# A change to a kernel

A Trainium2 kernel in Tile for eight cores. Each change is traced through the code before it is run; then its result is given, and at the end why.

## The inputs

From the reference program:

~~~python
kernel_name = 'mk_seq_postln_d1_jaxref_r8_398a40'
~~~

The reference program's inputs, by name, type and shape, before any split over the cores:

~~~text
L0_attn_x: bfloat16 [2, 1024, 128]
L0_attn_wq: bfloat16 [128, 128]
L0_attn_wk: bfloat16 [128, 128]
L0_attn_wv: bfloat16 [128, 128]
L0_attn_wgq: bfloat16 [128, 64]
L0_attn_wgk: bfloat16 [128, 64]
L0_attn_wgv: bfloat16 [128, 64]
L0_attn_r_out_w: bfloat16 [64, 128]
L0_attn_gate_local_w: bfloat16 [16, 8]
L0_attn_gate_remote_w: bfloat16 [16, 8]
L0_attn_w_out: bfloat16 [128, 128]
L0_ffn_w1_w: bfloat16 [512, 128]
L0_ffn_w1_s: bfloat16 [512]
L0_ffn_w2_w: bfloat16 [512, 128]
L0_ffn_w2_s: bfloat16 [512]
L0_ffn_h1_w: bfloat16 [512, 512]
L0_ffn_h1_s: bfloat16 [512]
L0_ffn_h2_w: bfloat16 [512, 512]
L0_ffn_h2_s: bfloat16 [512]
L0_ffn_w3_w: bfloat16 [128, 512]
L0_ffn_w3_s: bfloat16 [128]
~~~

## The kernel

This version passes the check below.

~~~python
import numpy as np
import ml_dtypes
from concourse import bass, mybir
from concourse.replica_groups import get_cc_xor_peer_info
BF = mybir.dt.bfloat16
F32 = mybir.dt.float32
ACT = mybir.ActivationFunctionType
OP = mybir.AluOpType
NEG = -1.0e30
EPS = 1e-5
SC = 1.0 / float(np.sqrt(8.0))
def input_shard_spec():
    return {"L0_attn_x": ("core_a", None, None)}
def _tables():
    p = np.arange(128)
    a = {}
    a["ident"] = np.eye(128, dtype=np.float32)
    key = (p % 32)[:, None]
    q = np.arange(32)[None, :]
    prev = np.where(key > q, 0.0, NEG)
    own = np.where(key <= q, 0.0, NEG)
    pat = np.concatenate([prev, own], 1)
    first = np.concatenate([np.full_like(prev, NEG), own], 1)
    a["mask"] = np.concatenate([first, pat], 1)
    a["hm"] = (((p // 8) % 4)[:, None] == np.arange(4)[None, :]).astype(np.float32)
    a["hm8"] = ((p // 8)[:, None] == np.arange(8)[None, :]) / 16.0
    lat = np.zeros((16, 4, 128), np.float32)
    for c in range(4):
        for g in range(16):
            lat[g, c, :] = np.where((p % 64) > 16 * c + g, NEG, 0.0)
    a["lat"] = lat.reshape(16, 512)
    qg = np.zeros((16, 256), np.float32)
    for g in range(16):
        qg[g, 16 * g : 16 * g + 16] = 1.0
    a["qg"] = qg
    d = np.arange(128)
    a["vm"] = (((d // 8) % 4)[None, :] == (p // 32)[:, None]).astype(np.float32)
    a["bd"] = ((d // 8)[None, :] == (p // 8)[:, None]).astype(np.float32)
    d64 = np.arange(64)
    gv = np.zeros((128, 4, 64), np.float32)
    for hp in range(4):
        gv[:, hp, :] = (d64 // 8)[None, :] == (2 * hp + p // 64)[:, None]
    a["gv"] = gv.reshape(128, 256) / 16.0
    def pack(names):
        off, o, cols = {}, 0, []
        for n in names:
            w = a[n].shape[1]
            off[n] = (o, w)
            o += w
            cols.append(a[n])
        return np.ascontiguousarray(np.concatenate(cols, 1)).astype(ml_dtypes.bfloat16), off
    return pack(["ident", "mask", "hm", "hm8"]), pack(["vm", "bd", "gv"]), pack(["lat"]), qg.astype(ml_dtypes.bfloat16)
def kernel(tc, ins, outs):
    nc = tc.nc
    out = outs[0]
    ET = mybir.EngineType
    i_ = {k.replace("L0_attn_", "").replace("L0_ffn_", ""): v[tuple([slice(None)] * len(v.shape))] for k, v in ins.items()}
    x = i_["x"]
    (ca_np, ca_off), (cb_np, cb_off), (cl_np, cl_off), qg_np = _tables()
    ca_dram = nc.inline_tensor(ca_np, name="const_a")
    cb_dram = nc.inline_tensor(cb_np, name="const_b")
    cl_dram = nc.inline_tensor(cl_np, name="const_l")
    qg_dram = nc.inline_tensor(qg_np, name="const_q")
    WA, WB = ca_np.shape[1], cb_np.shape[1]
    with tc.manual_schedule(), tc.sbuf_pool(name="sb", bufs=1) as sb, tc.psum_pool(name="ps", bufs=1) as ps:
        tiles = {}
        def T(name, shape, dt=BF):
            if name not in tiles:
                tiles[name] = sb.tile(shape, dt, name=name)
            return tiles[name]
        bank = [ps.tile([128, 512], F32, name=f"bank{k}") for k in range(8)]
        every = T("every", [128, 7, 256])
        xall = T("xall", [128, 1056])
        xT = T("xT", [128, 288])
        cl = T("cl", [80, 512])
        gqT = T("gqT", [80, 256])
        gkx = T("gkx", [80, 4, 2, 64])
        ca = T("ca", [128, WA])
        cb = T("cb", [128, WB])
        wq, wk, wv = (T(n, [128, 128]) for n in ("wq", "wk", "wv"))
        wgq, wgk, wgv = (T(n, [128, 64]) for n in ("wgq", "wgk", "wgv"))
        r_out = T("r_out", [64, 128])
        w_out = T("w_out", [128, 128])
        gcol = T("gcol", [128, 2, 1])
        w1T, w2T = (T(n, [128, 1, 512]) for n in ("w1T", "w2T"))
        h1T, h2T = (T(n, [128, 4, 512]) for n in ("h1T", "h2T"))
        w3T = T("w3T", [128, 4, 128])
        s_bf = T("s_bf", [128, 4, 4])
        s3 = T("s3", [128, 128])
        warm = T("warm", [128, 512])
        Vm = T("Vm", [128, 9, 128])
        eps = T("eps", [128, 1], F32)
        tiny = T("tiny", [128, 1], F32)
        nc.sync.dma_start(out=ca[:], in_=ca_dram[:, :])
        nc.sync.dma_start_transpose(out=xall[:, 32:1056].rearrange("p (o t) -> p o t", o=1), in_=x[0])
        nc.gpsimd.dma_start(out=wk[:], in_=i_["wk"])
        nc.gpsimd.dma_start(out=wq[:], in_=i_["wq"])
        nc.gpsimd.dma_start(out=wgq[:], in_=i_["wgq"])
        nc.vector.memset(warm[:], 0.0)
        nc.scalar.preload_act_table_set("natural_log_exp_and_others")
        nc.scalar.activation(out=tiny[:], in_=warm[:, 0:1], func=ACT.Exp)
        nc.sync.dma_start(out=wv[:], in_=i_["wv"])
        nc.scalar.dma_start(out=cb[:], in_=cb_dram[:, :])
        nc.scalar.dma_start(out=wgk[:], in_=i_["wgk"])
        nc.scalar.dma_start(out=wgv[:], in_=i_["wgv"])
        nc.sync.dma_start(out=cl[64:80, :], in_=cl_dram[:, :])
        nc.scalar.dma_start(out=gqT[64:80, :], in_=qg_dram[:, :])
        with nc.allow_non_contiguous_dma(reason="per-partition scalars"):
            for k, n in enumerate(["gate_local_w", "gate_remote_w"]):
                nc.gpsimd.dma_start(out=gcol[:, k, :], in_=i_[n].rearrange("h (d o) -> (h d) o", o=1))
        nc.sync.dma_start_transpose(out=w1T[:], in_=i_["w1_w"])
        nc.sync.dma_start_transpose(out=w2T[:], in_=i_["w2_w"])
        nc.sync.dma_start_transpose(out=h1T[:], in_=i_["h1_w"])
        nc.sync.dma_start_transpose(out=h2T[:], in_=i_["h2_w"])
        nc.sync.dma_start_transpose(out=w3T[:], in_=i_["w3_w"])
        def A(n):
            o, w = ca_off[n]
            return ca[:, o : o + w]
        def B(n):
            o, w = cb_off[n]
            return cb[:, o : o + w]
        ident = A("ident")
        vmask = B("vm")
        gvmask = B("gv").rearrange("p (h d) -> p h d", d=64)
        def mm(o, lhsT, rhs, start=False, stop=True, **kw):
            nc.tensor.matmul(o, lhsT=lhsT, rhs=rhs, start=start, stop=stop, skip_group_check=True, **kw)
        def spin(b, n, w=512):
            for _ in range(n):
                mm(bank[b][:, 512 - w : 512], warm[:, 0:128], warm[:, 0:w], start=True)
        c_dve = nc.vector.partition_id() % 4
        nc.vector.memset(xall[:, 0:32], 0.0)
        nc.vector.memset(Vm[:], 0.0)
        nc.vector.memset(eps[:], EPS)
        nc.vector.memset(every[:], 0.0)
        chk = T("chk", [128, 512], F32)
        nc.vector.memset(chk[64:128, 256:512], 0.0)
        hm = T("hm", [128, 4], F32)
        mask0 = T("mask0", [128, 64])
        gcf = T("gcf", [128, 2], F32)
        wgb = T("wgb", [128, 2, 128])
        s_f = T("s_f", [128, 4, 4], F32)
        w3s = T("w3s", [128, 4, 128])
        gcat = T("gcat", [128, 4, 128])
        pooled = T("pooled", [128, 2, 64])
        tree = xall[:, 32:1056].rearrange("p (n j) -> p n j", j=16)
        for w in (8, 4, 2):
            nxt = T(f"tree{w}", [128, 64, w], F32)
            nc.gpsimd.tensor_tensor(out=nxt[:], in0=tree[:, :, 0:w], in1=tree[:, :, w : 2 * w], op=OP.add)
            tree = nxt
        nc.gpsimd.tensor_tensor(
            out=pooled[:], in0=tree[:, :, 0].unsqueeze(1).to_broadcast([128, 2, 64]),
            in1=tree[:, :, 1].unsqueeze(1).to_broadcast([128, 2, 64]), op=OP.add,
        )
        nc.gpsimd.tensor_copy(out=gcf[:], in_=gcol[:, :, 0])
        for k in range(2):
            nc.gpsimd.tensor_scalar(out=wgb[:, k, :], in0=B("bd"), scalar1=gcf[:, k : k + 1], scalar2=None, op0=OP.mult)
        nc.gpsimd.tensor_scalar(out=gcat[:, :, 64:128], in0=gvmask, scalar1=16.0, scalar2=None, op0=OP.mult)
        nc.gpsimd.dma_start(out=r_out[:], in_=i_["r_out_w"])
        nc.gpsimd.dma_start(out=w_out[:], in_=i_["w_out"])
        with nc.allow_non_contiguous_dma(reason="per-partition scales"):
            for k, n in enumerate(["w1_s", "w2_s", "h1_s", "h2_s"]):
                nc.gpsimd.dma_start(out=s_bf[:, k, :], in_=i_[n].rearrange("(c p) -> p c", p=128))
        nc.gpsimd.dma_start(out=s3[:], in_=i_["w3_s"].rearrange("(o d) -> o d", o=1).to_broadcast([128, 128]))
        nc.gpsimd.tensor_copy(out=s_f[:], in_=s_bf[:])
        for k in range(4):
            nc.gpsimd.tensor_tensor(out=w3s[:, k, :], in0=w3T[:, k, :], in1=s3[:], op=OP.mult)
        nc.vector.tensor_copy(out=xT[:], in_=xall[:, bass.ds(c_dve * 256, 288)])
        nc.vector.tensor_copy(out=hm[:], in_=A("hm"))
        o0, _ = ca_off["mask"]
        nc.vector.tensor_copy(out=mask0[:], in_=ca[:, bass.ds((c_dve + 3) // 4 * 64 + o0, 64)])
        xo = xT[:, 32:288]
        spin(7, 4)
        Qp, Kp, GQp = bank[7][:, 0:256], bank[4:6], bank[7][0:64, 256:512]
        S = bank[0:4]
        def mask_init(r):
            mm(
                S[r][:, 64:512].rearrange("p (b w) -> p b w", w=64), ident,
                A("mask")[:, 64:128].unsqueeze(1).to_broadcast([128, 7, 64]), start=True, stop=False,
            )
        def score(r):
            for kb in range(-1, 8):
                lo = max(0, 64 * kb + 32)
                hi = min(512, 64 * kb + 96)
                q0, q1 = max(0, 32 * kb), min(256, 32 * kb + 64)
                mm(S[r][:, lo:hi], Km[32 * r : 32 * r + 32, kb + 1, :, :], qT[32 * r : 32 * r + 32, q0:q1])
        for r in range(4):
            mask_init(r)
        for k in range(2):
            mm(Kp[k][:, 0:288], wk[:], xT[:], start=True)
        mm(Qp, wq[:], xo, start=True)
        mm(GQp, wgq[:], xo)
        for r in range(4):
            mm(S[r][:, 0:64], ident, mask0[:], stop=False)
        Km = T("Km", [128, 9, 4, 32])
        qT = T("qT", [128, 256])
        kv = [k[:, 0:288].rearrange("p (b w) -> p b w", w=32) for k in Kp]
        km = []
        for h in range(2):
            km.append(nc.scalar.activation(out=Km[:, :, h, :], in_=kv[0], func=ACT.Copy, scale=hm[:, h : h + 1]))
        for h in range(2, 4):
            k = nc.vector.tensor_scalar(out=Km[:, :, h, :], in0=kv[1], scalar1=hm[:, h : h + 1], scalar2=None, op0=OP.mult)
            for o in km[:2]:
                tc.declare_no_dep(k.ins, o.ins, reason="disjoint head columns of Km")
        nc.scalar.activation(out=qT[:], in_=Qp, func=ACT.Copy)
        nc.scalar.activation(out=gqT[0:64, :], in_=GQp, func=ACT.Copy)
        PG = bank[4]
        Vb = [PG[:, 192:480], bank[6][:, 0:288]]
        wvv = wv[:].rearrange("p (r h d) -> p r h d", r=4, h=4)
        for heads in ((1, 2, 3), (0,)):
            for kb in range(9):
                for h in heads:
                    mm(
                        Vb[min(h, 1)][32 * h : 32 * h + 32, 32 * kb : 32 * kb + 32].rearrange("p (r d) -> p r d", d=8),
                        xT[:, 32 * kb : 32 * kb + 32], wvv[:, :, h, :], start=True, tile_position=(0, 32 * h),
                    )
        vc = []
        for h in range(4):
            p0 = 32 * h
            dst = Vm[p0 : p0 + 32].rearrange("p k (r c) -> p (k r) c", c=32)[:, :, 8 * h : 8 * h + 8]
            src = Vb[min(h, 1)][p0 : p0 + 32].rearrange("p (k d) -> p k d", d=8)
            if h < 1:
                vc.append(nc.scalar.activation(out=dst, in_=src, func=ACT.Copy))
            else:
                v = nc.vector.tensor_copy(out=dst, in_=src)
                for o in vc:
                    tc.declare_no_dep(v.ins, o.ins, reason="different partitions of Vm")
        nc.vector.tensor_copy(
            out=gkx[64:80].rearrange("p h a n -> p h (a n)"),
            in_=cl[64:80, bass.ds(c_dve * 128, 128)].unsqueeze(1).to_broadcast([16, 4, 128]),
        )
        PT = [T(f"PT{r}", [128, 512]) for r in range(4)]
        PR = [T(f"PR{g}", [128, 2, 256]) for g in range(2)]
        ez = T("ez", [128, 512], F32)
        for r in range(3):
            score(r)
        mm(PG[:, 128:192], pooled[:].rearrange("p a n -> p (a n)"), wgv[:], start=True)
        mm(PG[0:64, 64:128], wgk[:], pooled[:, 0, :])
        score(3)
        nc.vector.tensor_tensor(
            out=gkx[0:64].rearrange("p h a n -> p (h a) n"), in0=PG[0:64, 64:128].unsqueeze(1).to_broadcast([64, 8, 64]),
            in1=A("hm8")[0:64, :].unsqueeze(2).to_broadcast([64, 8, 64]), op=OP.mult,
        )
        nc.vector.tensor_tensor(
            out=gcat[:, :, 0:64], in0=PG[:, 128:192].unsqueeze(1).to_broadcast([128, 4, 64]), in1=gvmask, op=OP.mult,
        )
        onesbd = vmask[:, 0:32]
        OD = bank[6]
        def attend(r):
            P = PT[r]
            o = OD[32 * r : 32 * r + 32, 0:256]
            dn = OD[32 * r : 32 * r + 32, 256:512]
            for kb in (0, 2, 4, 6, -1, 1, 3, 5, 7):
                lo = max(0, 64 * kb + 32)
                hi = min(512, 64 * kb + 96)
                q0, q1 = max(0, 32 * kb), min(256, 32 * kb + 64)
                mm(o[:, q0:q1], Vm[:, kb + 1, 32 * r : 32 * r + 32], P[:, lo:hi], start=(kb == 0), stop=(kb % 2 != 0), tile_position=(0, 32 * r))
            Pv = P[:].rearrange("p (b w) -> p b w", w=64)
            dv = dn.rearrange("p (b w) -> p b w", w=32)
            mm(dv, onesbd, Pv[:, :, 32:64], stop=False, tile_position=(0, 32 * r))
            mm(dv, onesbd, Pv[:, :, 0:32], tile_position=(0, 32 * r))
        for r in range(4):
            nc.scalar.activation(out=PT[r][:], in_=S[r][:], func=ACT.Exp, scale=SC)
        Zp = bank[7]
        attend(0)
        for k in range(2):
            mm(Zp[:, 256 * k : 256 * k + 256], wgb[:, k, :], qT[:], start=(k == 0))
        nc.scalar.activation(out=ez[:], in_=Zp[:], func=ACT.Exp, scale=-1.0)
        Sr = bank[0:2]
        def remote_scores():
            for hp in range(4):
                g, pp = hp // 2, hp % 2
                mm(Sr[g][:, 256 * pp : 256 * pp + 256], gkx[:, hp].rearrange("p a n -> p (a n)"), gqT[:], start=(pp == 0))
        remote_scores()
        for g in range(2):
            nc.scalar.activation(out=PR[g][:].rearrange("p a q -> p (a q)"), in_=Sr[g][:], func=ACT.Exp, scale=SC)
        attend(1)
        nc.vector.tensor_scalar(out=ez[:], in0=ez[:], scalar1=1.0e18, scalar2=1.0, op0=OP.min, op1=OP.add)
        attend(2)
        attend(3)
        RD = bank[5]
        def remote_sums():
            for hp in range(4):
                mm(RD[:, 0:256], gcat[:, hp, :], PR[hp // 2][:, hp % 2, :], start=(hp == 0), stop=(hp == 3))
        remote_sums()
        def layernorm(src, nm, dt):
            st = T("st" + nm, [128, 2, 6], F32)
            mv = T("mv" + nm, [128, 2, 2], F32)
            rs = T("rs" + nm, [128, 2], F32)
            ys = T("ys" + nm, [128, 2, 128], dt)
            for t in range(2):
                nc.vector.bn_stats(out=st[:, t, :], in_=src[t])
            for t in range(2):
                nc.vector.bn_aggr(out=mv[:, t, :], in_=st[:, t, :])
            nc.scalar.activation(out=rs[:], in_=mv[:, :, 1], func=ACT.Ln, bias=eps[:])
            nc.scalar.activation(out=rs[:], in_=rs[:], func=ACT.Exp, scale=-0.5)
            for t in range(2):
                nc.vector.tensor_scalar(
                    out=ys[:, t, :], in0=src[t],
                    scalar1=mv[:, t, 0:1], scalar2=None, op0=OP.subtract,
                )
            return ys, rs
        def dense_gelu(src, wT, k, nm, banks, last=False):
            dst = [T(f"{nm}{c}", [128, 256]) for c in range(4)]
            order = [(c, j) for j in range(4) for c in range(3)] + [(3, j) for j in range(4)]
            for c, j in order:
                mm(bank[banks + c][:, 0:256], wT[:, j, 128 * c : 128 * c + 128], src[j][:], start=(j == 0), stop=(j == 3))
            for c in range(4):
                w = 128 if last and c == 3 else 256
                for o in range(0, 256, w):
                    nc.scalar.activation(out=dst[c][:, o : o + w], in_=bank[banks + c][:, o : o + w], func=ACT.Gelu, scale=s_f[:, k, c : c + 1])
            return dst
        okm = T("okm", [128, 1])
        onecol = T("onecol", [128, 1])
        flag = T("flag", [1, 1], mybir.dt.int32)
        nc.vector.memset(onecol[:], 1.0)
        def guard_flag():
            sq = T("sq", [128, 512], F32)
            ok = T("ok", [128, 512])
            nc.vector.tensor_tensor(out=sq[:], in0=chk[:], in1=chk[:], op=OP.mult)
            nc.vector.tensor_scalar(out=ok[:], in0=sq[:], scalar1=1600.0, scalar2=None, op0=OP.is_le)
            nc.vector.tensor_reduce(out=okm[:], in_=ok[:], axis=mybir.AxisListType.X, op=OP.min)
        def finish_attention(spins):
            lz = T("lz", [128, 512], F32)
            ld = T("ld", [128, 256], F32)
            lnd, lnr = chk[:, 0:256], chk[0:64, 256:512]
            lr = T("lr", [64, 256], F32)
            nc.scalar.activation(out=lz[:], in_=ez[:], func=ACT.Ln)
            nc.scalar.activation(out=lnd, in_=OD[:, 256:512], func=ACT.Ln)
            nc.scalar.activation(out=lnr, in_=RD[64:128, 0:256], func=ACT.Ln)
            nc.vector.tensor_tensor(out=ld[:], in0=lnd, in1=lz[:, 0:256], op=OP.add)
            nc.scalar.activation(out=lr[:], in_=lnr, func=ACT.Exp, scale=-1.0)
            nc.scalar.activation(out=lz[:, 256:512], in_=lz[:, 256:512], func=ACT.Exp, scale=-1.0)
            nc.scalar.activation(out=ld[:], in_=ld[:], func=ACT.Exp, scale=-1.0)
            rem = T("rem", [64, 256])
            nc.vector.tensor_tensor(out=rem[:], in0=lr[:], in1=RD[0:64, 0:256], op=OP.mult)
            if spins:
                spin(1, 5)
            Rp = bank[4][:, 0:256]
            mm(Rp, r_out[:], rem[:], start=True)
            re_ = T("re_", [128, 256])
            lo_ = T("lo_", [128, 256])
            nc.vector.tensor_tensor(out=lo_[:], in0=ld[:], in1=OD[:, 0:256], op=OP.mult)
            nc.vector.tensor_tensor(out=re_[:], in0=lz[:, 256:512], in1=Rp, op=OP.mult)
            xq = xo.rearrange("p (q t) -> p t q", t=2)
            lov = lo_[:].rearrange("p (q t) -> p t q", t=2)
            rev = re_[:].rearrange("p (q t) -> p t q", t=2)
            Yp = [bank[3][:, 0:128], bank[2][:, 0:128]]
            for t in range(2):
                mm(Yp[t], xq[:, t, :], ident, start=True, stop=False)
            for t in range(2):
                mm(Yp[t], lov[:, t, :], w_out[:], stop=False)
            for t in range(2):
                mm(Yp[t], rev[:, t, :], w_out[:])
            if spins:
                spin(0, 5)
            ysa, rsa = layernorm(Yp, "a", BF)
            dg = [T(f"dg{t}", [128, 128]) for t in range(2)]
            nc.scalar.preload_act_table_set("silu_and_others")
            for t in range(2):
                nc.vector.tensor_scalar(out=dg[t][:], in0=ident, scalar1=rsa[:, t : t + 1], scalar2=None, op0=OP.mult)
            x1T = T("x1T", [128, 256])
            for t in range(2):
                mm(bank[6 + t][:, 0:128], ysa[:, t, :], dg[t][:], start=True)
            for t in range(2):
                nc.vector.tensor_copy(out=x1T[:, 128 * t : 128 * t + 128], in_=bank[6 + t][:, 0:128])
            return x1T
        def feed_forward(x1T, check):
            hA = [T(f"hA{c}", [128, 256]) for c in range(4)]
            for c in range(4):
                mm(bank[c][:, 0:256], w1T[:, 0, 128 * c : 128 * c + 128], x1T[:], start=True)
                mm(bank[c + 4][:, 0:256], w2T[:, 0, 128 * c : 128 * c + 128], x1T[:], start=True)
                sg = T(f"sg{c}", [128, 256], F32)
                nc.scalar.activation(out=sg[:], in_=bank[c][:, 0:256], func=ACT.Silu, scale=s_f[:, 0, c : c + 1])
                nc.vector.scalar_tensor_tensor(out=hA[c][:], in0=bank[c + 4][:, 0:256], scalar=s_f[:, 1, c : c + 1], in1=sg[:], op0=OP.mult, op1=OP.mult)
            if check:
                guard_flag()
            nc.scalar.preload_act_table_set("gelu_and_others")
            hB = dense_gelu(hA, h1T, 2, "hB", 0)
            hC = dense_gelu(hB, h2T, 3, "hC", 4, last=True)
            nc.scalar.preload_act_table_set("natural_log_exp_and_others")
            if check:
                mm(bank[3][0:1, 256:257], okm[:], onecol[:], start=True)
                nc.vector.tensor_scalar(out=flag[:], in0=bank[3][0:1, 256:257], scalar1=127.5, scalar2=None, op0=OP.is_lt)
            Fp = [bank[0][:, 0:128], bank[1][:, 0:128]]
            for t in range(2):
                mm(Fp[t], x1T[:, 128 * t : 128 * t + 128], ident, start=True, stop=False)
            for j in range(4):
                for t in range(2):
                    mm(Fp[t], hC[j][:, 128 * t : 128 * t + 128], w3s[:, j, :], stop=(j == 3))
            ysb, rsb = layernorm(Fp, "b", F32)
            mine = T("mine", [128, 2, 128])
            f1 = nc.scalar.activation(out=mine[:, 1, :], in_=ysb[:, 1, :], func=ACT.Copy, scale=rsb[:, 1:2])
            nc.vector.tensor_scalar(out=mine[:, 0, :], in0=ysb[:, 0, :], scalar1=rsb[:, 0:1], scalar2=None, op0=OP.mult)
            return mine
        def remax():
            for r in range(4):
                mask_init(r)
                mm(S[r][:, 0:64], ident, mask0[:], stop=False)
                score(r)
            for r in range(4):
                nc.scalar.activation(out=sx[:], in_=S[r][:], func=ACT.Copy)
                nc.vector.transpose(out=st_[:], in_=sx[:])
                v = st_[:].rearrange("p (b w) -> p b w", w=64)
                nc.vector.tensor_reduce(out=mx[:, 0:8], in_=v, axis=mybir.AxisListType.X, op=OP.max)
                nc.vector.tensor_tensor(out=v, in0=v, in1=mx[:, 0:8].unsqueeze(2).to_broadcast([128, 8, 64]), op=OP.subtract)
                nc.vector.transpose(out=sx[:], in_=st_[:])
                nc.scalar.activation(out=PT[r][:], in_=sx[:], func=ACT.Exp, scale=SC)
            remote_scores()
            for g in range(2):
                nc.scalar.activation(out=sx[:], in_=Sr[g][:], func=ACT.Copy)
                nc.vector.transpose(out=st_[:], in_=sx[:])
                v = st_[:].rearrange("p (b w) -> p b w", w=32)
                nc.vector.tensor_reduce(out=mx[:], in_=v, axis=mybir.AxisListType.X, op=OP.max)
                for k in range(4):
                    o = 32 * (k ^ 1)
                    nc.vector.tensor_copy(out=my[32 * k : 32 * k + 32, :], in_=mx[o : o + 32, :])
                nc.vector.tensor_tensor(out=mx[:], in0=mx[:], in1=my[:], op=OP.max)
                nc.vector.tensor_tensor(out=v, in0=v, in1=mx[:].unsqueeze(2).to_broadcast([128, 16, 32]), op=OP.subtract)
                nc.vector.transpose(out=sx[:], in_=st_[:])
                nc.scalar.activation(out=PR[g][:].rearrange("p a q -> p (a q)"), in_=sx[:], func=ACT.Exp, scale=SC)
            for r in range(4):
                attend(r)
            remote_sums()
        sx = T("sx", [128, 512], F32)
        st_ = T("st_", [128, 512], F32)
        mx = T("mx", [128, 16], F32)
        my = T("my", [128, 16], F32)
        x1T = finish_attention(True)
        with tc.collective(replica_groups=[list(range(8))], shared_outs=[every[:]], sems=3) as cc:
            recv = cc.sems
            groups = ((1, 2, 3), (4, 5, 6), (7,))
            mine = feed_forward(x1T, True)
            fl = nc.values_load(flag[0:1, 0:1], min_val=0, max_val=1)
            with tc.If(fl > 0):
                remax()
                feed_forward(finish_attention(False), False)
            m2 = mine[:].rearrange("p t d -> p (t d)")
            for arm in tc.SwitchCoreId([ET.Pool]):
                r = arm.logical % 8
                if r:
                    to = get_cc_xor_peer_info(arm.logical, r, node_id_4=arm.node_id_4)
                    cc.remote_dma(every[:, r - 1, :], m2, remote_sem=recv[(r - 1) // 3], pid=to.peer_pid, routing_id=to.peer_routing_id, dma_engine_mask=to.peer_dma_mask)
                else:
                    cc.wait_entry_barrier(synchronizes=[])
                    for g, ks in enumerate(groups):
                        n = sum(get_cc_xor_peer_info(arm.logical + k, k, node_id_4=arm.node_id_4).peer_dma_mask.bit_count() for k in ks)
                        cc.wait_inc(recv[g], n, acquire=[every[:, ks[0] - 1 : ks[-1], :]])
        ov = out[:, :, :].rearrange("b (s p t) d -> p (b s) (t d)", p=128, t=2)
        nc.scalar.dma_start(out=ov[:, 0, :], in_=m2)
        for g, ks in enumerate(groups):
            q = nc.scalar if g == 1 else nc.sync
            q.dma_start(out=ov[:, ks[0] : ks[-1] + 1, :], in_=every[:, ks[0] - 1 : ks[-1], :])
~~~

## The check

Each version is built for the chip and then run in the instruction-level simulator with its race detector on. The run must end, and the outputs must be finite and agree with the reference within bounds. A version can fail by a data race, a semaphore race, a deadlock, NaN or inf, wrong values, a read of memory that it has not written, or a refusal by the build. The simulator fills memory that was never written with NaN and refuses most reads of bytes that still belong to an earlier tile. Tile gives a tile its slot at its first write; tiles of one tag take their slots in the order in which the code first writes them, while other ready work may be reordered; a deadlock over slots is found when the kernel is built.

## Change 1, to the kernel above

~~~diff
--- before.py
+++ after.py
@@ -41,6 +41,9 @@
     for hp in range(4):
         gv[:, hp, :] = (d64 // 8)[None, :] == (2 * hp + p // 64)[:, None]
     a["gv"] = gv.reshape(128, 256) / 16.0
+    a["hb"] = ((p // 8) % 4)[:, None] == (p // 32)[None, :]
+    for g in range(2):
+        a[f"rb{g}"] = ((((p // 8) // 4) == g)[:, None] & (((p // 8) % 2)[:, None] == (p // 64)[None, :]) & (p < 64)[:, None])
     def pack(names):
         off, o, cols = {}, 0, []
         for n in names:
@@ -49,17 +52,18 @@
             o += w
             cols.append(a[n])
         return np.ascontiguousarray(np.concatenate(cols, 1)).astype(ml_dtypes.bfloat16), off
-    return pack(["ident", "mask", "hm", "hm8"]), pack(["vm", "bd", "gv"]), pack(["lat"]), qg.astype(ml_dtypes.bfloat16)
+    return pack(["ident", "mask", "hm", "hm8"]), pack(["vm", "bd", "gv"]), pack(["lat"]), pack(["hb", "rb0", "rb1"]), qg.astype(ml_dtypes.bfloat16)
 def kernel(tc, ins, outs):
     nc = tc.nc
     out = outs[0]
     ET = mybir.EngineType
     i_ = {k.replace("L0_attn_", "").replace("L0_ffn_", ""): v[tuple([slice(None)] * len(v.shape))] for k, v in ins.items()}
     x = i_["x"]
-    (ca_np, ca_off), (cb_np, cb_off), (cl_np, cl_off), qg_np = _tables()
+    (ca_np, ca_off), (cb_np, cb_off), (cl_np, cl_off), (cd_np, cd_off), qg_np = _tables()
     ca_dram = nc.inline_tensor(ca_np, name="const_a")
     cb_dram = nc.inline_tensor(cb_np, name="const_b")
     cl_dram = nc.inline_tensor(cl_np, name="const_l")
+    cd_dram = nc.inline_tensor(cd_np, name="const_d")
     qg_dram = nc.inline_tensor(qg_np, name="const_q")
     WA, WB = ca_np.shape[1], cb_np.shape[1]
     with tc.manual_schedule(), tc.sbuf_pool(name="sb", bufs=1) as sb, tc.psum_pool(name="ps", bufs=1) as ps:
@@ -73,6 +77,7 @@
         xall = T("xall", [128, 1056])
         xT = T("xT", [128, 288])
         cl = T("cl", [80, 512])
+        cd = T("cd", [128, 384])
         gqT = T("gqT", [80, 256])
         gkx = T("gkx", [80, 4, 2, 64])
         ca = T("ca", [128, WA])
@@ -89,8 +94,8 @@
         s3 = T("s3", [128, 128])
         warm = T("warm", [128, 512])
         Vm = T("Vm", [128, 9, 128])
-        eps = T("eps", [128, 1], F32)
         tiny = T("tiny", [128, 1], F32)
+        first = T("first", [128, 1], F32)
         nc.sync.dma_start(out=ca[:], in_=ca_dram[:, :])
         nc.sync.dma_start_transpose(out=xall[:, 32:1056].rearrange("p (o t) -> p o t", o=1), in_=x[0])
         nc.gpsimd.dma_start(out=wk[:], in_=i_["wk"])
@@ -98,11 +103,12 @@
         nc.gpsimd.dma_start(out=wgq[:], in_=i_["wgq"])
         nc.vector.memset(warm[:], 0.0)
         nc.scalar.preload_act_table_set("natural_log_exp_and_others")
-        nc.scalar.activation(out=tiny[:], in_=warm[:, 0:1], func=ACT.Exp)
+        nc.scalar.activation(out=first[:], in_=warm[:, 0:1], func=ACT.Exp)
         nc.sync.dma_start(out=wv[:], in_=i_["wv"])
         nc.scalar.dma_start(out=cb[:], in_=cb_dram[:, :])
         nc.scalar.dma_start(out=wgk[:], in_=i_["wgk"])
         nc.scalar.dma_start(out=wgv[:], in_=i_["wgv"])
+        nc.sync.dma_start(out=cd[:], in_=cd_dram[:, :])
         nc.sync.dma_start(out=cl[64:80, :], in_=cl_dram[:, :])
         nc.scalar.dma_start(out=gqT[64:80, :], in_=qg_dram[:, :])
         with nc.allow_non_contiguous_dma(reason="per-partition scalars"):
@@ -113,6 +119,10 @@
         nc.sync.dma_start_transpose(out=h1T[:], in_=i_["h1_w"])
         nc.sync.dma_start_transpose(out=h2T[:], in_=i_["h2_w"])
         nc.sync.dma_start_transpose(out=w3T[:], in_=i_["w3_w"])
+        with nc.allow_non_contiguous_dma(reason="per-partition scales"):
+            for k, n in enumerate(["w1_s", "w2_s", "h1_s", "h2_s"]):
+                nc.sync.dma_start(out=s_bf[:, k, :], in_=i_[n].rearrange("(c p) -> p c", p=128))
+        nc.sync.dma_start(out=s3[:], in_=i_["w3_s"].rearrange("(o d) -> o d", o=1).to_broadcast([128, 128]))
         def A(n):
             o, w = ca_off[n]
             return ca[:, o : o + w]
@@ -130,7 +140,10 @@
         c_dve = nc.vector.partition_id() % 4
         nc.vector.memset(xall[:, 0:32], 0.0)
         nc.vector.memset(Vm[:], 0.0)
-        nc.vector.memset(eps[:], EPS)
+        nc.vector.memset(tiny[:], 1.0e-30)
+        cpow = T("cpow", [128, 2, 2], F32)
+        nc.vector.memset(cpow[:, 0, :], -0.5)
+        nc.vector.memset(cpow[:, 1, :], -1.0)
         nc.vector.memset(every[:], 0.0)
         chk = T("chk", [128, 512], F32)
         nc.vector.memset(chk[64:128, 256:512], 0.0)
@@ -151,26 +164,16 @@
             out=pooled[:], in0=tree[:, :, 0].unsqueeze(1).to_broadcast([128, 2, 64]),
             in1=tree[:, :, 1].unsqueeze(1).to_broadcast([128, 2, 64]), op=OP.add,
         )
-        nc.gpsimd.tensor_copy(out=gcf[:], in_=gcol[:, :, 0])
-        for k in range(2):
-            nc.gpsimd.tensor_scalar(out=wgb[:, k, :], in0=B("bd"), scalar1=gcf[:, k : k + 1], scalar2=None, op0=OP.mult)
         nc.gpsimd.tensor_scalar(out=gcat[:, :, 64:128], in0=gvmask, scalar1=16.0, scalar2=None, op0=OP.mult)
         nc.gpsimd.dma_start(out=r_out[:], in_=i_["r_out_w"])
         nc.gpsimd.dma_start(out=w_out[:], in_=i_["w_out"])
-        with nc.allow_non_contiguous_dma(reason="per-partition scales"):
-            for k, n in enumerate(["w1_s", "w2_s", "h1_s", "h2_s"]):
-                nc.gpsimd.dma_start(out=s_bf[:, k, :], in_=i_[n].rearrange("(c p) -> p c", p=128))
-        nc.gpsimd.dma_start(out=s3[:], in_=i_["w3_s"].rearrange("(o d) -> o d", o=1).to_broadcast([128, 128]))
-        nc.gpsimd.tensor_copy(out=s_f[:], in_=s_bf[:])
-        for k in range(4):
-            nc.gpsimd.tensor_tensor(out=w3s[:, k, :], in0=w3T[:, k, :], in1=s3[:], op=OP.mult)
         nc.vector.tensor_copy(out=xT[:], in_=xall[:, bass.ds(c_dve * 256, 288)])
         nc.vector.tensor_copy(out=hm[:], in_=A("hm"))
         o0, _ = ca_off["mask"]
         nc.vector.tensor_copy(out=mask0[:], in_=ca[:, bass.ds((c_dve + 3) // 4 * 64 + o0, 64)])
         xo = xT[:, 32:288]
         spin(7, 4)
-        Qp, Kp, GQp = bank[7][:, 0:256], bank[4:6], bank[7][0:64, 256:512]
+        Qp, Kp, GQp = bank[7][:, 0:256], bank[5][:, 0:288], bank[7][0:64, 256:512]
         S = bank[0:4]
         def mask_init(r):
             mm(
@@ -185,24 +188,33 @@
                 mm(S[r][:, lo:hi], Km[32 * r : 32 * r + 32, kb + 1, :, :], qT[32 * r : 32 * r + 32, q0:q1])
         for r in range(4):
             mask_init(r)
-        for k in range(2):
-            mm(Kp[k][:, 0:288], wk[:], xT[:], start=True)
+        mm(Kp, wk[:], xT[:], start=True)
         mm(Qp, wq[:], xo, start=True)
         mm(GQp, wgq[:], xo)
         for r in range(4):
             mm(S[r][:, 0:64], ident, mask0[:], stop=False)
+        Kb = T("Kb", [128, 9, 32])
         Km = T("Km", [128, 9, 4, 32])
         qT = T("qT", [128, 256])
-        kv = [k[:, 0:288].rearrange("p (b w) -> p b w", w=32) for k in Kp]
-        km = []
-        for h in range(2):
-            km.append(nc.scalar.activation(out=Km[:, :, h, :], in_=kv[0], func=ACT.Copy, scale=hm[:, h : h + 1]))
-        for h in range(2, 4):
-            k = nc.vector.tensor_scalar(out=Km[:, :, h, :], in0=kv[1], scalar1=hm[:, h : h + 1], scalar2=None, op0=OP.mult)
-            for o in km[:2]:
-                tc.declare_no_dep(k.ins, o.ins, reason="disjoint head columns of Km")
+        big = T("big", [128, 4], F32)
+        prod = T("prod", [128, 2])
+        shift = T("shift", [128, 6], F32)
+        def reach(o, n, src):
+            nc.vector.tensor_reduce(out=big[0:n, o : o + 1], in_=src, axis=mybir.AxisListType.X, op=OP.max, apply_absolute_value=True)
+        def products(k, n):
+            o = 2 * k
+            nc.vector.scalar_tensor_tensor(out=prod[0:n, k : k + 1], in0=big[0:n, o : o + 1], scalar=-SC, in1=big[0:n, o + 1 : o + 2], op0=OP.mult, op1=OP.mult)
+        nc.scalar.activation(out=Kb[:].rearrange("p b w -> p (b w)"), in_=Kp, func=ACT.Copy)
+        reach(0, 128, Qp)
         nc.scalar.activation(out=qT[:], in_=Qp, func=ACT.Copy)
         nc.scalar.activation(out=gqT[0:64, :], in_=GQp, func=ACT.Copy)
+        for h in range(4):
+            nc.vector.tensor_scalar(out=Km[:, :, h, :], in0=Kb[:], scalar1=hm[:, h : h + 1], scalar2=None, op0=OP.mult)
+        def shifts(dst, src):
+            nc.vector.tensor_scalar(out=dst, in0=src, scalar1=70.0, scalar2=0.0, op0=OP.add, op1=OP.min)
+        BS = bank[5]
+        reach(1, 128, Kb[:].rearrange("p b w -> p (b w)"))
+        products(0, 128)
         PG = bank[4]
         Vb = [PG[:, 192:480], bank[6][:, 0:288]]
         wvv = wv[:].rearrange("p (r h d) -> p r h d", r=4, h=4)
@@ -213,17 +225,11 @@
                         Vb[min(h, 1)][32 * h : 32 * h + 32, 32 * kb : 32 * kb + 32].rearrange("p (r d) -> p r d", d=8),
                         xT[:, 32 * kb : 32 * kb + 32], wvv[:, :, h, :], start=True, tile_position=(0, 32 * h),
                     )
-        vc = []
-        for h in range(4):
+        for h in (1, 2, 3, 0):
             p0 = 32 * h
             dst = Vm[p0 : p0 + 32].rearrange("p k (r c) -> p (k r) c", c=32)[:, :, 8 * h : 8 * h + 8]
             src = Vb[min(h, 1)][p0 : p0 + 32].rearrange("p (k d) -> p k d", d=8)
-            if h < 1:
-                vc.append(nc.scalar.activation(out=dst, in_=src, func=ACT.Copy))
-            else:
-                v = nc.vector.tensor_copy(out=dst, in_=src)
-                for o in vc:
-                    tc.declare_no_dep(v.ins, o.ins, reason="different partitions of Vm")
+            nc.scalar.activation(out=dst, in_=src, func=ACT.Copy)
         nc.vector.tensor_copy(
             out=gkx[64:80].rearrange("p h a n -> p h (a n)"),
             in_=cl[64:80, bass.ds(c_dve * 128, 128)].unsqueeze(1).to_broadcast([16, 4, 128]),
@@ -231,6 +237,15 @@
         PT = [T(f"PT{r}", [128, 512]) for r in range(4)]
         PR = [T(f"PR{g}", [128, 2, 256]) for g in range(2)]
         ez = T("ez", [128, 512], F32)
+        for r in range(4):
+            mm(
+                BS[:, 288 + r : 289 + r], cd[32 * r : 32 * r + 32, 0:128], prod[32 * r : 32 * r + 32, 0:1],
+                start=(r == 0), tile_position=(32 * r, 0),
+            )
+        shifts(shift[:, 0:4], BS[:, 288:292])
+        nc.vector.tensor_copy(out=gcf[:], in_=gcol[:, :, 0])
+        for k in range(2):
+            nc.vector.tensor_scalar(out=wgb[:, k, :], in0=B("bd"), scalar1=gcf[:, k : k + 1], scalar2=None, op0=OP.mult)
         for r in range(3):
             score(r)
         mm(PG[:, 128:192], pooled[:].rearrange("p a n -> p (a n)"), wgv[:], start=True)
@@ -243,6 +258,17 @@
         nc.vector.tensor_tensor(
             out=gcat[:, :, 0:64], in0=PG[:, 128:192].unsqueeze(1).to_broadcast([128, 4, 64]), in1=gvmask, op=OP.mult,
         )
+        reach(2, 64, PG[0:64, 64:128])
+        reach(3, 64, gqT[0:64, :])
+        products(1, 64)
+        Zp = bank[7]
+        zc = T("zc", [128, 512], F32)
+        for k in range(2):
+            mm(Zp[:, 256 * k : 256 * k + 256], wgb[:, k, :], qT[:], start=(k == 0))
+        nc.vector.tensor_scalar(out=zc[:], in0=Zp[:], scalar1=-80.0, scalar2=None, op0=OP.max)
+        for g in range(2):
+            mm(BS[:, 292 + g : 293 + g], cd[0:64, 128 + 128 * g : 256 + 128 * g], prod[0:64, 1:2], start=(g == 0))
+        shifts(shift[:, 4:6], BS[:, 292:294])
         onesbd = vmask[:, 0:32]
         OD = bank[6]
         def attend(r):
@@ -259,12 +285,15 @@
             mm(dv, onesbd, Pv[:, :, 32:64], stop=False, tile_position=(0, 32 * r))
             mm(dv, onesbd, Pv[:, :, 0:32], tile_position=(0, 32 * r))
         for r in range(4):
-            nc.scalar.activation(out=PT[r][:], in_=S[r][:], func=ACT.Exp, scale=SC)
-        Zp = bank[7]
+            nc.scalar.activation(out=PT[r][:], in_=S[r][:], func=ACT.Exp, scale=SC, bias=shift[:, r : r + 1])
+        gate = T("gate", [128, 512], F32)
+        nc.scalar.activation(out=ez[:], in_=zc[:], func=ACT.Exp, scale=-1.0)
+        nc.gpsimd.tensor_scalar(out=ez[:], in0=ez[:], scalar1=1.0, scalar2=None, op0=OP.add)
+        nc.gpsimd.tensor_tensor(out=gate[:], in0=ez[:], in1=cpow[:, 1, 0:1].to_broadcast([128, 512]), op=OP.pow)
+        nc.gpsimd.tensor_copy(out=s_f[:], in_=s_bf[:])
+        for k in range(4):
+            nc.gpsimd.tensor_tensor(out=w3s[:, k, :], in0=w3T[:, k, :], in1=s3[:], op=OP.mult)
         attend(0)
-        for k in range(2):
-            mm(Zp[:, 256 * k : 256 * k + 256], wgb[:, k, :], qT[:], start=(k == 0))
-        nc.scalar.activation(out=ez[:], in_=Zp[:], func=ACT.Exp, scale=-1.0)
         Sr = bank[0:2]
         def remote_scores():
             for hp in range(4):
@@ -272,9 +301,8 @@
                 mm(Sr[g][:, 256 * pp : 256 * pp + 256], gkx[:, hp].rearrange("p a n -> p (a n)"), gqT[:], start=(pp == 0))
         remote_scores()
         for g in range(2):
-            nc.scalar.activation(out=PR[g][:].rearrange("p a q -> p (a q)"), in_=Sr[g][:], func=ACT.Exp, scale=SC)
+            nc.scalar.activation(out=PR[g][:].rearrange("p a q -> p (a q)"), in_=Sr[g][:], func=ACT.Exp, scale=SC, bias=shift[:, 4 + g : 5 + g])
         attend(1)
-        nc.vector.tensor_scalar(out=ez[:], in0=ez[:], scalar1=1.0e18, scalar2=1.0, op0=OP.min, op1=OP.add)
         attend(2)
         attend(3)
         RD = bank[5]
@@ -291,8 +319,8 @@
                 nc.vector.bn_stats(out=st[:, t, :], in_=src[t])
             for t in range(2):
                 nc.vector.bn_aggr(out=mv[:, t, :], in_=st[:, t, :])
-            nc.scalar.activation(out=rs[:], in_=mv[:, :, 1], func=ACT.Ln, bias=eps[:])
-            nc.scalar.activation(out=rs[:], in_=rs[:], func=ACT.Exp, scale=-0.5)
+            nc.gpsimd.tensor_scalar(out=rs[:], in0=mv[:, :, 1], scalar1=EPS, scalar2=None, op0=OP.add)
+            nc.gpsimd.tensor_tensor(out=rs[:], in0=rs[:], in1=cpow[:, 0, :], op=OP.pow)
             for t in range(2):
                 nc.vector.tensor_scalar(
                     out=ys[:, t, :], in0=src[t],
@@ -320,27 +348,25 @@
             nc.vector.tensor_scalar(out=ok[:], in0=sq[:], scalar1=1600.0, scalar2=None, op0=OP.is_le)
             nc.vector.tensor_reduce(out=okm[:], in_=ok[:], axis=mybir.AxisListType.X, op=OP.min)
         def finish_attention(spins):
-            lz = T("lz", [128, 512], F32)
             ld = T("ld", [128, 256], F32)
+            lr = T("lr", [64, 256], F32)
+            go = T("go", [128, 256], F32)
+            rem = T("rem", [64, 256])
+            re_ = T("re_", [128, 256])
+            lo_ = T("lo_", [128, 256])
             lnd, lnr = chk[:, 0:256], chk[0:64, 256:512]
-            lr = T("lr", [64, 256], F32)
-            nc.scalar.activation(out=lz[:], in_=ez[:], func=ACT.Ln)
-            nc.scalar.activation(out=lnd, in_=OD[:, 256:512], func=ACT.Ln)
-            nc.scalar.activation(out=lnr, in_=RD[64:128, 0:256], func=ACT.Ln)
-            nc.vector.tensor_tensor(out=ld[:], in0=lnd, in1=lz[:, 0:256], op=OP.add)
+            nc.scalar.activation(out=lnd, in_=OD[:, 256:512], func=ACT.Ln, bias=tiny[:])
+            nc.scalar.activation(out=lnr, in_=RD[64:128, 0:256], func=ACT.Ln, bias=tiny[64:128])
+            nc.vector.tensor_tensor(out=go[:], in0=gate[:, 0:256], in1=OD[:, 0:256], op=OP.mult)
             nc.scalar.activation(out=lr[:], in_=lnr, func=ACT.Exp, scale=-1.0)
-            nc.scalar.activation(out=lz[:, 256:512], in_=lz[:, 256:512], func=ACT.Exp, scale=-1.0)
-            nc.scalar.activation(out=ld[:], in_=ld[:], func=ACT.Exp, scale=-1.0)
-            rem = T("rem", [64, 256])
+            nc.scalar.activation(out=ld[:], in_=lnd, func=ACT.Exp, scale=-1.0)
             nc.vector.tensor_tensor(out=rem[:], in0=lr[:], in1=RD[0:64, 0:256], op=OP.mult)
             if spins:
                 spin(1, 5)
             Rp = bank[4][:, 0:256]
             mm(Rp, r_out[:], rem[:], start=True)
-            re_ = T("re_", [128, 256])
-            lo_ = T("lo_", [128, 256])
-            nc.vector.tensor_tensor(out=lo_[:], in0=ld[:], in1=OD[:, 0:256], op=OP.mult)
-            nc.vector.tensor_tensor(out=re_[:], in0=lz[:, 256:512], in1=Rp, op=OP.mult)
+            nc.vector.tensor_tensor(out=lo_[:], in0=ld[:], in1=go[:], op=OP.mult)
+            nc.vector.tensor_tensor(out=re_[:], in0=gate[:, 256:512], in1=Rp, op=OP.mult)
             xq = xo.rearrange("p (q t) -> p t q", t=2)
             lov = lo_[:].rearrange("p (q t) -> p t q", t=2)
             rev = re_[:].rearrange("p (q t) -> p t q", t=2)
@@ -377,7 +403,6 @@
             nc.scalar.preload_act_table_set("gelu_and_others")
             hB = dense_gelu(hA, h1T, 2, "hB", 0)
             hC = dense_gelu(hB, h2T, 3, "hC", 4, last=True)
-            nc.scalar.preload_act_table_set("natural_log_exp_and_others")
             if check:
                 mm(bank[3][0:1, 256:257], okm[:], onecol[:], start=True)
                 nc.vector.tensor_scalar(out=flag[:], in0=bank[3][0:1, 256:257], scalar1=127.5, scalar2=None, op0=OP.is_lt)
@@ -393,6 +418,7 @@
             nc.vector.tensor_scalar(out=mine[:, 0, :], in0=ysb[:, 0, :], scalar1=rsb[:, 0:1], scalar2=None, op0=OP.mult)
             return mine
         def remax():
+            nc.scalar.preload_act_table_set("natural_log_exp_and_others")
             for r in range(4):
                 mask_init(r)
                 mm(S[r][:, 0:64], ident, mask0[:], stop=False)
~~~

### Trace

1. The diff, in order:
   - `_tables` gains `hb`, `rb0` and `rb1` (128x128 each), packed as `cd` with 384 columns. It now returns five items.
   - `cd` is loaded on sync. `eps` is dropped, `tiny` becomes a constant 1e-30, and `first` takes the warm-up Exp.
   - The `s_bf` and `s3` loads move to sync. `cpow` [128,2,2] is new.
   - The gate-weight work moves from Pool to Vector. `s_f` and `w3s` move later on Pool.
   - K is projected once into bank 5, copied to `Kb`, then masked into `Km` on Vector.
   - `reach`, `products` and `shifts` fill `big`, `prod` and `shift` through `BS = bank[5]`, columns 288 to 293.
   - The Vm copies all go to ScalarE, and their no-dep declarations go.
   - `Zp` moves earlier, with `zc` as its clamp. `gate` is computed on Pool with `pow`, and the `PT` and `PR` exps take a bias.
   - Layernorm uses Pool `pow`. `finish_attention` uses `gate`, `go` and `tiny`. The natural-log table preload moves into `remax`.

2. Tables. `_tables` returns ca, cb, cl, cd, qg, and the unpack names the same five. `hb` broadcasts [128,1] against [1,128]; each `rb` likewise. 3 x 128 = 384 equals `T("cd", [128, 384])`. Closed.

3. Moved DMAs. Could sync refuse `s_bf` as a casting DMA? Casting needs GpSimd. The inputs listing gives the scales as bfloat16. `nc.gpsimd.tensor_copy(out=s_f[:], in_=s_bf[:])` widens a bf16 tile, so the load into `s_bf` does not cast. `wv` and the transposes already go on sync into bf16 tiles. `s_f` and `w3s` are still written before the feed-forward reads them. No fault shown.

4. K path. `mm(Kp, wk[:], xT[:], start=True)` writes bank 5 columns 0:288. ScalarE copies it to `Kb`, and Vector writes the four heads of `Km`, h = 0..3, from SBUF. `hm` is written earlier. `reach(0, 128, Qp)` on Vector and the `qT` copy on ScalarE both read bank 7. It is one tensor, so Tile orders two engines on one bank. `Kp` and `Qp` are different banks.

5. Removed no-dep declarations only add ordering. Vm is zeroed on Vector, then written by ScalarE in the order 1, 2, 3, 0, so the dependency is tracked. Bank 4 is first written by the Vb matmuls, then after the copies by `PG[:, 128:192]` with start.

6. Bound algebra. Row block r of `hb` sums the 8 products of head `col // 32`, so `shift[:, r]` is constant over the keys and queries of one head. That cancels in the softmax. `rb{g}` gives partition half a the sum over heads 4g+a and 4g+2+a, and `Sr[g]` holds head 4g+2pp+a. The shift covers both halves of the columns and cancels too.
   `reach(2, 64, PG[0:64, 64:128])` takes the pooled sum, while `hm8` divides by 16, so this bound is up to 16 times loose. Could it underflow? The denominator then becomes 1e-30, whose log is about -69. 69 squared exceeds 1600, the flag is set, and `remax` recomputes without `shift`. Finite and corrected.

7. Written before read. `big` columns 0 and 1 are full, columns 2 and 3 have 64 rows. `prod[0:64, 1:2]` reads exactly those rows. `shift[:, 0:4]` and `shift[:, 4:6]` both precede their exps. `tiny[64:128]` lines up with `RD[64:128]`. `gate` is finite, since exp(80) is about 5.5e34. Pool reads only SBUF here. For `pow` on Pool the Trainium skill does not say; the printed lines show no contrary rule.

8. Tables of ScalarE. After the gelu set, only a Copy follows on the first pass, and Copy is in every set. `remax` loads the exp and log set before its first Exp. The second `finish_attention` runs under it. Closed.

9. Queue cycle? PE runs Vb, then four BS matmuls, three scores, PG, `score(3)`, Zp, two BS matmuls, attend. Vector runs `products(0)`, then `shifts` (needs the BS four), `wgb`, `gkx` (needs PG), `zc` (needs Zp, which needs `wgb`). Every wait points backwards in the written order, so there is no deadlock.

10. The four BS matmuls. They are:
    `BS[:, 288 + r : 289 + r], cd[32 * r : 32 * r + 32, 0:128], prod[32 * r : 32 * r + 32, 0:1], start=(r == 0), tile_position=(32 * r, 0)`.
    - r = 0: row tile 0, output bank 5 column 288, all 128 partitions, start clears the bits of the bank.
    - r = 1: row tile 32, bank 5 column 289, no start, bits clear, overwrite.
    - r = 3: row tile 96, bank 5 column 291.
    The flags are right if the writes run in order. But do the four overlap? Each uses a different row group, so the TensorE page has such matmuls concurrent, about 4 ns apart. All four write the same bank and all four quadrants.

11. Is anything ordering them? They sit back to back on the PE queue, all waiting on the same `prod` write. No instruction of another engine lies between r and r+1. Tile gives two TensorE instructions queue order only. The Trainium skill's PSUM page says different row tiles may not access one PSUM bank at the same time and that software must keep them apart. It measured an error at four or more columns and silently wrong sums at one or two.

12. Does the earlier code share this shape? `score(r)` also uses row tile 32r, but writes `S[r]`, a separate bank per row tile. `attend` and the Vb loop use column tiles `(0, 32 * h)`, which may share a bank on disjoint partitions. So this pattern is new and nothing closes it.

13. The second BS pair. Both use `cd[0:64, ...]` and `prod[0:64, 1:2]`: the same row position, so in order. The start at g = 0 clears bits only, and columns 288 to 291 have already been read by the first `shifts`. Later `RD` starts fresh in bank 5. Closed.

14. Weighing. Shapes, bounds, tables and queue order hold, and the loose remote bound is backed by the guard. The remaining fault is four row tiles writing bank 5 with nothing between them, a PSUM bank conflict met early on every core. The doubt is whether the check models row-tile concurrency; if it treats PE as serial, the values come out right. The forecast is a data race in PSUM, with a pass the main alternative.

Verdict before the run: it fails with a data race (chance of passing: 47 in 100).

### Result

The version failed with a data race.

~~~text
concourse.bass_interp.WorkerRaceCondition: Worker process crashed during simulation: 1 (exit code 1), 2 (exit code 1), 3 (exit code 1), 4 (exit code 1), 5 (exit code 1), 6 (exit code 1), 7 (exit code 1), 8 (exit code 1)
Worker 1 raised bass_rust.PsumBankConflict: PSUM bank conflict (core 0): PE WRITE(bank5_107) and the earlier PE WRITE(bank5_107) both use PSUM bank 5, partitions 0-31, and nothing orders them: the earlier instruction is PE instruction #104 and engine PE is only synchronized with PE instructions through #22. PSUM collision: two Tensor Engine matmuls from different row tiles (stationary operands at SBUF partitions 0 and 32, tiling mode 32x128) write the same PSUM bank quadrant (partitions 0-127 and 0-127) without ordering. The PE array runs different row tiles of one tiling mode concurrently; on [cut]
Prior Instruction I-277 :  PE Matmult wait:S[DVE_88]>=18 out=[dt.float32@bank5_107_set+288:[[512, 128], [1, 1]]] in=[dt.bfloat16@prod_217_set:[[2, 32], [1, 1]], dt.bfloat16@cd_114_set:[[384, 32], [1, 128]]] start_tensor_calc=True stop_tensor_calc=True tile_size=(32, 128) tile_position=(0, 0) ldweights=False  layer=timed_kernel
Current Instruction I-278 :  PE Matmult out=[dt.float32@bank5_107_set+289:[[512, 128], [1, 1]]] in=[dt.bfloat16@prod_217_set+64:[[2, 32], [1, 1]], dt.bfloat16@cd_114_set+12288:[[384, 32], [1, 128]]] start_tensor_calc=False stop_tensor_calc=True tile_size=(32, 128) tile_position=(32, 0) ldweights=False  layer=timed_kernel
Prior Instruction Traceback:
File "kernel.py", line 241, in kernel
mm(
File "kernel.py", line 136, in mm
nc.tensor.matmul(o, lhsT=lhsT, rhs=rhs, start=start, stop=stop, skip_group_check=True, **kw)
~~~

## Trying a fix

Steps 10 and 11 found it: I-277 and I-278 are the r = 0 and r = 1 matmuls into bank 5, columns 288 and 289, at row tiles 0 and 32. A repair must merge the row tiles: mask `prod` by row block, contract 128 rows.

~~~diff
--- before.py
+++ after.py
@@ -238,9 +238,10 @@
         PR = [T(f"PR{g}", [128, 2, 256]) for g in range(2)]
         ez = T("ez", [128, 512], F32)
-        for r in range(4):
-            mm(
-                BS[:, 288 + r : 289 + r], cd[32 * r : 32 * r + 32, 0:128], prod[32 * r : 32 * r + 32, 0:1],
-                start=(r == 0), tile_position=(32 * r, 0),
-            )
+        prodr = T("prodr", [128, 4])
+        nc.vector.tensor_tensor(
+            out=prodr[:], in0=vmask[:, 0:32].rearrange("p (r d) -> p r d", d=8)[:, :, 0],
+            in1=prod[:, 0:1].to_broadcast([128, 4]), op=OP.mult,
+        )
+        mm(BS[:, 288:292], cd[:, 0:128], prodr[:], start=True)
         shifts(shift[:, 0:4], BS[:, 288:292])
         nc.vector.tensor_copy(out=gcf[:], in_=gcol[:, :, 0])
~~~

Columns 0, 8, 16 and 24 of `vm` are one exactly where `p // 32` is r, so one full-height matmul gives the same four sums and no second row tile writes bank 5. The new tile holds 8 bytes per partition, and its Vector write precedes the matmul. The later pair shares row position 0. What remains is a fault the early stop hid, chiefly Pool `pow` or the accuracy of the shifted softmax; a pass is likelier. Chance of passing: 79 in 100.

The patched version passed the check.

The run confirms that the single 128-row matmul into columns 288 to 291 passes the check; the patched version was not run on a chip. The patch cures the fault, since only one row tile now forms these sums. It gives up the possible overlap of the four small matmuls and makes `prodr`, and so the first `shifts`, wait for the load of `cb`. The shifts, `gate` and `pow` stay. Merging the row tiles was not the only repair, as "must" says above: a separate bank for each row tile, or a semaphore wait between the matmuls, would also meet the rule.

## Why change 1 failed

The rule that decides the case is in the Trainium skill's PSUM page: different row tiles of one tiling mode may not write one bank quadrant at once, and queue order does not keep them apart. Before the change, bank 5 took no matmul from a second row tile, and `score(r)` gave each row tile its own bank.

A chip may give wrong sums too: the skill page measured silently wrong sums at one or two columns, and each output here is one column wide.

The trace in hindsight. The forecast was right. Steps 10 and 11 decided it, and they hold. Step 12 correctly separated `score(r)`, which gives each row tile its own bank. Step 6 is wrong in one detail against the code: `reach(2, 64, ...)` omits the division by 16 altogether, so the remote bound is at least 16 times loose, not "up to 16 times"; its argument from the guard does not depend on that factor. Recounted: 3 x 128 = 384, columns 288 to 293, and 69 squared = 4761, above 1600.

Step 7 left `pow` on Pool without positive support. The patched version passed with it kept, which settles it for the check only. Step 14's doubt, whether the check models concurrent row tiles, is settled by the message: it does. The remaining closures, such as the bound algebra in step 6, are consistent with that pass.

To carry over. When a change splits a contraction into matmuls at different `tile_position` rows, check that matmuls from different row tiles of one tiling mode write different PSUM banks or different 32-partition quadrants of a bank, or that a wait or an explicit drain orders them; disjoint columns and queue order do not separate them.
